# A change to a kernel

A Trainium2 kernel in Tile. Each change is traced through the code before it is run; then its result is given, and at the end why.

## The inputs

From the reference program:

~~~python
kernel_name = 'mk_gnn_resnorm_d1_gnn_r8_608c05'
~~~

The reference program's inputs, by name, type and shape:

~~~text
x: float32 [6250, 256]
src: int32 [200000]
dst: int32 [200000]
L0_gnn_W_gc: float32 [256, 256]
L0_gnn_b_gc: float32 [256]
L0_gnn_W_res: float32 [256, 256]
L0_gnn_b_res: float32 [256]
L0_gnn_Wg: float32 [256, 64]
L0_gnn_bg: float32 [64]
L0_gnn_w1: float32 [64, 256, 512]
L0_gnn_b1: float32 [64, 512]
L0_gnn_w2: float32 [64, 512, 256]
L0_gnn_b2: float32 [64, 256]
L0_gnn_gamma: float32 [256]
L0_gnn_beta: float32 [256]
~~~

## The kernel

This version passes the check below. Parts that the changes do not touch are left out, as marked.

~~~python
from contextlib import ExitStack
import concourse.bass as bass
import concourse.tile as tile
from concourse import mybir
from concourse.bass import ds
from concourse.masks import make_identity
from concourse._compat import with_exitstack
F32 = mybir.dt.float32
F32R = mybir.dt.float32r
BF16 = mybir.dt.bfloat16
FP16 = mybir.dt.float16
I32 = mybir.dt.int32
U16 = mybir.dt.uint16
# ... lines 14 to 20 left out
PSUM = bass.MemoryType.PSUM
DRAM = bass.MemoryType.DRAM
DVE_E = mybir.EngineType.DVE
# ... lines 24 to 26 left out
N = 6250
TP = 125
NT = N // TP
D = 256
# ... lines 31 to 36 left out
NGR = 1568
NGU = -(-NE // 128)
WIN = 128
WIDE = WIN + 4
ACW = N + WIN
# ... lines 42 to 44 left out
UNIT = 0.25
UNIT_CODE, CLASS_CODE = 13 << 2, 8 << 2
NU = -(-NT // 3)
# ... lines 48 to 53 left out
HAVE = [max(r for r, s in SIZES if s > 128 * k) for k in range(1, MOST)]
ENDS = [r + sum(min(r, h) for h in HAVE) for r in HAVE]
COLS = E + sum(HAVE)
FULL = CAP // 128
# ... lines 58 to 64 stand in the diff
SYNCED = mybir.DependencyInfo(mybir.DependencyClass.Sync, mybir.DependencyReason.DATA)
def _node(g):
    return N * min(1.0, g * 128 / NE) ** 2
def _plan():
# ... lines 69 to 74 left out
    def fits(g, k, w, n):
        return span(g + (n - 1) * k, k) <= w and spread(g, (n - 1) * k) + 1.0 + w <= WIDE and span(g, n * k) <= WIN
    def cost(k, w, n):
        te = (13.8 + n * k * (0.027 + 0.0071 * w)) / 0.83
        ve = (4.0 + n * (0.19 + k * (0.105 + 0.0089 * w))) / 0.8
        return max(te, ve, (8.5 + n * 0.35) / 0.83)
    dense, g, us = [], 0, 10.0
    while us < (NGU - g) * 1.45:
# ... lines 83 to 108 left out
DENSE, GATHER = _plan()
GD = GATHER[0][0]
ND = len(DENSE)
WMAX = max(c[2] for c in DENSE)
NPM = -(-max(c[3] for c in DENSE) // 8) * 8
NC = ND + len(GATHER)
PAIRS = 8
# ... lines 116 to 125 left out
def gnn_moe_kernel(ctx, tc, x_in, x_turned, src, dst, bases, nexts, firsts, parts, lasts, runs, W_gc, b_gc, W_res, b_res, Wg, bg, w1, b1, w2, b2,
                   gamma, beta, out):
    nc = tc.nc
    V, S, G, T = nc.vector, nc.scalar, nc.gpsimd, nc.tensor
    def floor_div(o, v, by):
        V.tensor_scalar(o, v, 1.0 / by, 0.5 / by - 0.5, op0=ALU.mult, op1=ALU.add)
        V.tensor_scalar(o, o, MAGIC, MAGIC, op0=ALU.add, op1=ALU.subtract)
# ... lines 133 to 142 left out
    def f32(ap):
        return ap.bitcast(F32)
# ... lines 145 to 151 left out
    const = ctx.enter_context(tc.tile_pool(name="const", bufs=1))
    ident = const.tile([128, 128], F32, name="ident")
    make_identity(nc, ident)
    iota_f = const.tile([128, 128], F32, name="iota_f")
    G.iota(iota_f, pattern=[[1, 128]], base=0, channel_multiplier=0,
           allow_small_or_imprecise_dtypes=True)
# ... lines 158 to 162 left out
    pidx = const.tile([128, 1], F32, name="pidx")
    G.iota(pidx, pattern=[[0, 1]], base=0, channel_multiplier=1,
           allow_small_or_imprecise_dtypes=True)
# ... lines 166 to 179 left out
    w_gc = picked.bitcast(F32)[:, :2 * D].rearrange("p (k d) -> p k d", k=2)
    with tc.tile_pool(name="edges", bufs=1) as ep, \
            tc.tile_pool(name="ps_s", bufs=1, space=PSUM) as ps_s, \
            tc.tile_pool(name="ps_g", bufs=1, space=PSUM) as ps_g, ExitStack() as later:
# ... lines 184 to 186 left out
        place_in = ep.tile([128, NQ * PAIRS], U16, name="place_in")
        floor_in = ep.tile([128, TP, 2], U16, name="floor_in")
        keyg = ep.tile([128, NGR - GD], FP16, name="keyg")
        okc = ep.tile([128, ND], F32, name="okc")
        places = ep.tile([ND, NPM], I32, name="places")
        base_i = ep.tile([1, NC], I32, name="base_i")
        step_i = ep.tile([1, ND], I32, name="step_i")
        shift = ep.tile([128, NC + 1], F32, name="shift")
        okd = ep.tile([128, 1], F32, name="okd")
        s_out = ep.tile([TP, NT], F32, name="s_out")
        some = ep.tile([1, 1], I32, name="some")
        redo = ep.tile([1, 1], I32, name="redo")
        wipe = ep.tile([1, 1], I32, name="wipe")
        redo_f = ep.tile([1, 1], F32, name="redo_f")
        some_f = ep.tile([1, 1], F32, name="some_f")
        def pairs(t, c0, n, m):
            return t[:, c0:c0 + n].rearrange("p (c r) -> p c r", r=2)[:, :, None, :] \
                .to_broadcast([128, n // 2, m, 2])
        def hot_pairs(o, t, c0, n, m):
            V.tensor_tensor(o, pairs(t, c0, n, m),
# ... lines 207 to 213 stand in the diff
            return pair_of[t // 2][:, t % 2, :]
        banks = [ps_s.tile([128, 512], F32, name=f"sm{i}") for i in range(2)]
        spare_bank = ps_g.tile([128, 512], F32, name="spare", tag="pg")
        def projected(t0, bank, w):
            to = bank[:TP, :].rearrange("p (u d) -> p u d", u=2)
            for u in range(2):
                for k in range(2):
                    T.matmul(to[:, u, :], quad_of[(t0 + u) // 4][:, (t0 + u) % 4, k, :], w[:, k, :], start=(k == 0), stop=(k == 1))
            return to
        manual = later.enter_context(ExitStack())
        manual.enter_context(tc.manual_schedule())
        nmis = ep.tile([128, 3], F32, name="nmis")
        held_by = nmis[:, 2:3]
        off_place = ep.tile([1, 1], F32, name="off_place")
        with tc.tile_pool(name="late", bufs=1) as lp, tc.tile_pool(name="both", bufs=2) as bp, \
                tc.tile_pool(name="deg", bufs=1) as dp, tc.tile_pool(name="hot", bufs=2) as hp, \
                tc.tile_pool(name="ps_deg", bufs=1, space=PSUM) as ps_deg, \
                tc.tile_pool(name="ps_a", bufs=2, space=PSUM) as ps_a:
# ... lines 232 to 240 left out
            srcf = dp.tile([128, NGR], F32, name="srcf")
            CG, NOW = 56, 64
            HEAD = 3 * CG
# ... lines 244 to 250 left out
            part = dp.tile([128, 2, ND], F32, name="part")
            G.dma_start(out=part, in_=parts.rearrange("p (k c) -> p k c", k=2))
# ... lines 253 to 255 left out
            G.dma_start(out=following[:, :GD], in_=nexts.to_broadcast([128, GD]))
            w_res = dp.tile([128, 2, D], F32, name="w_res")
            def x_quad(q):
                n = min(4, NT - 4 * q)
# ... lines 260 to 269 stand in the diff
            rows_w = dp.tile([128, 2, ND], F32, name="rows_w")
            a, wides = 0, []
            for c, (g0, k, w, n) in enumerate(DENSE):
                if c == ND - 1 or DENSE[c + 1][2] != w:
                    G.memset(wide[:, DENSE[a][0]:g0 + k * n], float(w - 1))
                    wides.append((DENSE[a][0], g0 + k * n, w))
                    S.activation(rows_w[:, 0, a:c + 1], ones[:, a:c + 1], AF.Copy, scale=float(w - 1))
                    a = c + 1
            S.activation(rows_w[:, 1, :], rows_w[:, 0, :], AF.Copy, scale=-1.0, bias=float(WIDE - 1))
# ... lines 279 to 282 left out
            G.tensor_scalar(held_by, pidx, float(NE % 128), float(NE // 128 - GD), op0=ALU.is_lt, op1=ALU.add)
            G.memset(zeros, 0.0)
            if GD % PAIRS:
# ... lines 286 to 331 left out
            run = dp.tile([128, NC], F32, name="run")
# ... lines 333 to 357 left out
            def off_windows():
                V.tensor_scalar(away[:, 1, :], okc, float(WIDE - 1), None, op0=ALU.is_gt)
                V.tensor_tensor(away[:, 3, :], first[:, 1:ND + 1], first[:, :ND], ALU.subtract)
                V.tensor_scalar(away[:, 3, :], away[:, 3, :], float(WIN - 1), None, op0=ALU.is_gt)
                V.tensor_tensor(away[:, 2, :], run[:, :ND], first[:, :ND], ALU.is_gt)
            def off_limits():
                V.tensor_tensor(limits[:, 0, :], limits[:, 0, :], run[0:1, :], ALU.is_gt)
                V.tensor_tensor(limits[:, 1, :], limits[:, 1, :], run[0:1, :], ALU.is_lt)
                V.tensor_reduce(off_place, limits.rearrange("p k c -> p (k c)"), AX.X, ALU.max)
            def placed():
# ... lines 368 to 370 left out
                pp = ps_a.tile([ND, 128], F32, name="pp", tag="pt")
                T.transpose(pp, clip, ident)
                V.tensor_tensor_scan(risen, ones[:ND, :NPM], pp[:, :NPM], 0.0, op0=ALU.mult, op1=ALU.max)
                V.tensor_copy(places, risen)
            degp = ps_deg.tile([128, LEVELS, 2], F32, name="degp")
            V.memset(degp, 0.0)
            def residual(t0):
                pr = projected(t0, ps_a.tile([128, 512], F32, name="pr"), w_res)
# ... lines 379 to 384 stand in the diff
                8: lambda: V.tensor_tensor(kd, dstf[:, :GD], base, ALU.subtract),
                10: lambda: V.scalar_tensor_tensor(kc, kd, 0.0, upmost, op0=ALU.max, op1=ALU.min),
                12: lambda: V.tensor_tensor(unfit, kc, kd, ALU.not_equal),
                16: lambda: S.activation(kd, unfit, AF.Copy, accum_out=nmis[:, 0:1]),
                17: lambda: S.activation(mf[:, :GD], unfit, AF.Copy, scale=-4.0 * FAR, bias=4.0 * FAR),
                18: lambda: V.tensor_scalar(past, keyg, 0.0, None, op0=ALU.is_ge),
                20: lambda: V.scalar_tensor_tensor(fit, keyg, float(WIN), past, op0=ALU.is_lt, op1=ALU.mult),
                21: lambda: S.activation(past, fit, AF.Copy, accum_out=nmis[:, 1:2]),
                22: lambda: S.activation(mf[:, GD:], fit, AF.Copy, scale=FAR),
                24: lambda: G.dma_start(out=mis_dram, in_=mf),
# ... lines 395 to 400 stand in the diff
                V.tensor_tensor(hot_row, pairs(code, c0, CG, LEVELS),
                                floors[:, None, :, :].to_broadcast([128, CG // 2, LEVELS, 2]), ALU.max)
                hot_col = hp.tile([128, CG // 2, NT, 2], BF16, name="hot_col")
                V.tensor_tensor(hot_col, pairs(hi_b, c0, CG, NT),
                                tiles_2[:, None, :, :].to_broadcast([128, CG // 2, NT, 2]), ALU.is_equal)
                bytes_of = hot_row.bitcast(FP8).rearrange("p c m (r b) -> p c m r b", r=2)
                if i == 2:
                    split(HEAD, NGR)
                    G.tensor_tensor(following[:, :GD], following[:, :GD], base, ALU.subtract)
                    V.scalar_tensor_tensor(upmost, following[:, :GD], 0.0, wide, op0=ALU.add, op1=ALU.min)
                    past_1 = kd_all.bitcast(BF16)
                    V.tensor_scalar(past_1, hi_b[:, :NQ * PAIRS], 2.0 * NU, None, op0=ALU.is_ge)
                    V.scalar_tensor_tensor(third, hi_b[:, :NQ * PAIRS], 4.0 * NU, past_1, op0=ALU.is_ge, op1=ALU.add, saturate=False)
                    class_in = upper.bitcast(BF16)[:, :NQ * PAIRS]
                    V.tensor_scalar(class_in, third, float(CLASS_CODE), float((1 << 8) + UNIT_CODE), op0=ALU.mult, op1=ALU.add)
                    V.scalar_tensor_tensor(place_in, lo_t[:, :NQ * PAIRS], 256.0, class_in, op0=ALU.mult, op1=ALU.add)
                    V.scalar_tensor_tensor(past_1, third, -2.0 * NU, hi_b[:, :NQ * PAIRS], op0=ALU.mult, op1=ALU.add)
                    for g, h, w in wides:
                        S.activation(wide[:, g:h], past_1[:, g:h], AF.Copy, scale=0.5 * w)
# ... lines 420 to 425 left out
                    nc.sync.dma_start(out=bgate, in_=bcast_rows(bg, TP))
                if i == 8:
                    G.tensor_tensor(bsum, bsum, bres, ALU.add)
                if i in masks:
# ... lines 430 to 441 stand in the diff
                    nc.scalar.dma_start(out=z_dram[6272:ACW, :], in_=zeros[:ACW - 6272, :])
                if i % 3 == 2 and 5 <= i <= 23:
                    r = (i - 2) // 3 * 7
                    nc.scalar.dma_start(out=z_dram[0:6272, :].rearrange("(p r) d -> p r d", p=128)[:, r - 7:r, :],
# ... lines 446 to 449 left out
                if i == 7:
                    S.activation(keyg[:, NGU - GD:], dstf[:, NGU:], AF.Copy)
                if i == NGR // CG - 1:
# ... lines 453 to 457 left out
            V.tensor_tensor(rise[:, 1:, :], dsb[:, 1:, :], dsb[:, :LEVELS - 1, :], ALU.subtract)
            V.tensor_mul(rise[:, 1:, :], rise[:, 1:, :], steps[:, :LEVELS - 1, :])
            level = dsb[:, 1:, 1]
            V.tensor_tensor(level, rise[:, 1:, 1], rise[:, :LEVELS - 1, 1], ALU.subtract)
# ... lines 462 to 468 stand in the diff
            V.tensor_scalar_max(s_out, pd, 1.0)
            S.activation(s_out, s_out, AF.Sqrt)
            off_windows()
            V.reciprocal(s_out, s_out)
# ... lines 473 to 476 left out
            V.tensor_scalar(okc, okc, pidx, None, op0=ALU.is_ge)
            pdm = ps_a.tile([128, 128], F32, name="pdm", tag="pt")
            T.transpose(pdm, bad.to_broadcast([128, 128]), ident)
            V.tensor_reduce(okd, pdm, AX.X, ALU.max)
            V.tensor_scalar(okd, okd, 0.0, None, op0=ALU.is_equal)
            V.tensor_scalar(okc, okc, okd, None, op0=ALU.mult)
            V.tensor_tensor(key[:, NOW:GD], kc[:, NOW:], wide[:, NOW:], ALU.add)
        V.tensor_scalar(below_b, iota_f[:TP, :TP], pidx[:TP], None, op0=ALU.is_gt, saturate=False)
        V.tensor_copy(ident_1[:, :TP], ident[:TP, :TP], saturate=False)
        V.tensor_scalar(ident_1[:, TP:], pidx[:TP], 0.0, None, op0=ALU.is_ge, saturate=False)
        def one_of(o, eb, n):
            V.tensor_tensor(o, eb[:, :, :, None].to_broadcast([TP, n, 2, E]),
                            iota_f[:TP, None, None, :E].to_broadcast([TP, n, 2, E]), ALU.is_equal)
        def ranked(o, tmp, pick, rk, n):
            first = V.tensor_tensor(tmp, pick, rk[:, :, None, :].to_broadcast([TP, n, 2, E]), ALU.mult).ins
            with nc.allow_low_precision(reason="whole numbers up to 124"):
# ... lines 493 to 497 left out
        with tc.tile_pool(name="xs", bufs=1) as xs, tc.tile_pool(name="hotg", bufs=2) as hg, \
                tc.tile_pool(name="res", bufs=1) as rsp, tc.tile_pool(name="rows", bufs=1) as rp, \
                tc.tile_pool(name="hotc", bufs=3) as hc, tc.tile_pool(name="cnt", bufs=1) as cp, \
# ... lines 501 to 508 stand in the diff
            NR = 8
            ring = []
            for i in range(NR):
                r = rp.tile([128, 2 * D + 2], F32R, name=f"r{i}")
# ... lines 513 to 518 stand in the diff
            def add_rows(pg, r, hot, first, last):
                T.matmul(pg, hot, r[:, D:], start=first, stop=False)
                T.matmul(pg[:, :D], hot, r[:, :D], start=False, stop=last)
            def rows_of(col, name):
                to = rsp.tile([WIN, WIN], F32, name=name)
                V.tensor_scalar(to, iota_f, shift[:, col:col + 1], None, op0=ALU.is_equal)
                return to
            def sums_done(res, c):
                row = nc.values_load(base_i[0:1, c:c + 1], engines=(SP_E,), min_val=0, max_val=N,
                                     skip_runtime_bounds_check_because="at most N")
                nc.sync.dma_start(out=z_dram[ds(row, WIN), :], in_=res)
            ends_met = {}
            live = {"carry": []}
# ... lines 532 to 550 stand in the diff
                if p not in held_rows:
                    return
                rows = held_rows.pop(p)
                bank = ps_c.tile([128, 512], F32, name="pc")[:TP].rearrange("p (u d) -> p u d", u=2)
# ... lines 555 to 562 stand in the diff
            def zero_rows(r):
                rows = y_dram[0:128 * YR, :].rearrange("(p r) d -> p r d", p=128)[:, r:r + 1, :] if r < YR else \
                    y_dram[128 * YR:2 * N, :].rearrange("(p r) d -> p r d", r=1)
                nc.sync.dma_start(out=rows, in_=h_dram[N:N + 1, :D].to_broadcast([rows.shape[0], D])
                                  .rearrange("p (r d) -> p r d", r=1))
            def left_edges():
# ... lines 569 to 571 left out
                pn = banks[1][0:1, :128]
                T.transpose(pn, nmis[:, 0:1], ident)
                spare = xs.tile([TP, 2], F32, name="s_in")
                nm, again = spare[0:1, 0:1], spare[0:1, 1:2]
                V.tensor_reduce(nm, pn, AX.X, ALU.max)
                V.tensor_scalar(again, nm, 1.0, off_place, op0=ALU.add, op1=ALU.max)
                V.tensor_scalar(redo_f, again, 1.0, None, op0=ALU.min)
                V.tensor_scalar(nm, nm, 1.0, float(NGU), op0=ALU.add, op1=ALU.mult)
# ... lines 580 to 589 stand in the diff
            def lo_of(q):
                if q < NQ:
                    lo = lo_bufs[q % 3]
                    V.tensor_tensor(lo[:, :, :TP, :], pairs(place_in, q * PAIRS, PAIRS, TP),
                                    floor_in[:, None, :, :].to_broadcast([128, PAIRS // 2, TP, 2]), ALU.max)
                    los[q] = lo.bitcast(WIDE8).rearrange("p c m (r b) -> p c m r b", r=2)
            def hot_of(q):
                if q < NQ:
                    m = NU * max(DENSE[groups[g][0]][2] for g in range(q * PAIRS, min(q * PAIRS + PAIRS, GD)))
                    hots[q] = hc.tile([128, PAIRS // 2, m, 2], BF16, name="hotk", padded_shape=[128, PAIRS // 2, NU * WMAX, 2])
                    hot_pairs(hots[q], key, q * PAIRS, PAIRS, m)
            making = {1: lo_of, 5: hot_of}
            def put_in(to, pc):
                return S.activation(to, pc, AF.Copy, scale=1.0 / UNIT)
            def apart(c, i, t0, t1):
                b, u = t0 // NU, t0 % NU
                each = words[c % 2].bitcast(U8).rearrange("p u (w f) -> p u w f", f=4)
                S.activation(counts[:, t0:t1, :], each[:TP, u:u + t1 - t0, :WIN, b], AF.Copy,
                             accum_out=read_sums[:, 6 * c + i:6 * c + i + 1])
# ... lines 609 to 656 stand in the diff
                if t % 12 == 7 and 0 <= 4 * (c - 1) + t // 12 <= YR:
                    zero_rows(4 * (c - 1) + t // 12)
                if t == 1:
                    nc.sync.dma_start(out=row_sums.bitcast(I32), in_=words[c % 2][TP:TP + 1, :, :WIN])
                if t == 24:
                    V.tensor_copy(row_sums, row_sums.bitcast(I32))
                if t == 30:
                    live["resd"] = rsp.tile([WIN, D + 2], F32, name="resd")
                    by = banks[(c + 1) % 2][:, 2 * D - 2:]
                    T.matmul(by, row_sums, two, start=True, stop=True)
                    S.activation(live["resd"][:, D:], by, AF.Copy, scale=ok)
                    S.copy(all_sums[:, c:c + 1], by[:, 0:1])
                if (c, t) == (ND - 1, 36):
                    read_right()
                if t == 3 and c:
                    taken(c - 1)
                if (c, t) == (ND - 1, NT - 1):
                    taken(c)
            def read_right():
# ... lines 676 to 678 left out
                bank = banks[ND % 2]
# ... lines 680 to 708 left out
            def x_make(z, xr, n, rows_x):
# ... lines 710 to 716 left out
                def scaled(u):
# ... lines 718 to 752 left out
            def x_rank(bank, n, toi, ranks, counted, picks):
# ... lines 754 to 765 left out
                def summed():
                    live["ranked"] = ranked(ranks, tmp, pick, bank[:TP, :n * E].rearrange("p (t e) -> p t e", t=n), n)
                def copied():
                    c = S.copy(counted, turned[:, :, TP]).ins
                    tc.add_manual_dep(c, live["ranked"].name, SYNCED, reason="one bank, one engine at a time")
                    S.copy(picks, turned[:, :, :TP], saturate=False)
# ... lines 772 to 782 left out
                    return
                live["x"] = (t0, *x_load(node_rows(z_dram, t0, 2), node_rows(r_dram, t0, 2), 2))
            def x_step(c, t):
                bank = banks[(c + 1) % 2]
# ... lines 787 to 793 stand in the diff
                if u in makes and live.get("steps"):
                    live["steps"].pop(0)()
                if u == turn:
                    now = live.pop("x", None)
                    if now:
                        live["xT"] = (now[0], x_turn(bank, now[2], 2))
                    if c and (c, t) != (ND - 1, 30):
                        x_next(c)
                if u == logits and "xT" in live:
                    x_logits(bank, live["xT"][1], 2)
                if u == tops[0] and "xT" in live:
                    t0 = live.pop("xT")[0]
                    live["steps"] = x_top(bank, 2, top[:, t0:t0 + 2, :], topi[:, t0:t0 + 2, :])
                    live["at_x"] = t0
                if u in tops and live.get("steps"):
                    live["steps"].pop(0)()
                if u == ranks[0] and "at_x" in live:
                    t0 = live.pop("at_x")
                    live["steps"] = x_rank(bank, 2, topi[:, t0:t0 + 2, :], rank_in[:, :, t0:t0 + 2],
                                           count_in[:, t0:t0 + 2], pick_t[:, t0:t0 + 2, :])
                for _ in range(ranks.count(u)):
                    if live.get("steps"):
                        live["steps"].pop(0)()
            def begin_rows():
                first_rows()
            def dense():
                made_of = 1
                cuts = [0, 9, NU, NU + 9, 2 * NU, 2 * NU + 8, NT]
# ... lines 822 to 831 left out
                g, n = 0, DENSE[0][1] * DENSE[0][3]
                for g in range(n):
                    yield 0.3, lambda g=g: count(g)
                    if g % 2 and made_of < NT:
                        yield 1.4, lambda t=made_of: both(t)
                        made_of += 2
                for p in range(6):
                    yield 0.0, lambda p=p: apart(0, p, cuts[p], cuts[p + 1])
# ... lines 840 to 853 stand in the diff
                                yield 0.0, lambda d=d, p=p: apart(d, p, cuts[p], cuts[p + 1])
                        if c == 0 and made_of <= NT + 1:
                            yield 1.4, lambda t=made_of: both(t)
                            made_of += 2
                            if made_of > NT + 1:
# ... lines 859 to 867 stand in the diff
            lead = sum(us for us, _ in work[:before_rows]) + LEAD
            every = (sum(us for us, _ in work) - lead - 5.0) / len(rows)
            batch = {}
            def hot_rows(n):
                if n >= len(rows):
                    return
                i, g = rows[n]
                m = min(HB, GATHER[i][0] + GATHER[i][1] - g)
                hot = hg.tile([128, HB, WIN], F32R, name="hot")
                V.tensor_tensor(hot[:, :m, :], keyg[:, g - GD:g - GD + m, None].to_broadcast([128, m, WIN]),
                                iota_f[:, None, :].to_broadcast([128, m, WIN]), ALU.is_equal)
                for u in range(m):
                    batch[n + u] = (hot[:, u, :], n + m if u == 0 else None)
            def gather(n):
                i, g = rows[n]
                g0, k = GATHER[i]
                if g == g0:
                    live["pg"] = ps_g.tile([WIN, D + 2], F32, name="pg", padded_shape=[WIN, 512])
                hot, further = batch.pop(n)
# ... lines 887 to 919 left out
            n_redo = nc.values_load(redo, min_val=0, max_val=1,
                                    skip_runtime_bounds_check_because="a flag")
            ge = later.enter_context(tc.tile_pool(name="gen", bufs=1))
            again = later.enter_context(tc.For_i(0, n_redo, 1))
            n_wipe = nc.values_load(wipe, min_val=0, max_val=1,
                                     skip_runtime_bounds_check_because="a flag")
            with tc.For_i(0, n_wipe, 1):
                for a, b in ((0, 6272), (6272, ACW)):
                    p = 128 if a == 0 else b - a
                    rows = z_dram[a:b, :].rearrange("(p r) d -> p r d", p=p)
                    nc.sync.dma_start(out=rows, in_=h_dram[N:N + 1, None, :D + 2].to_broadcast([p, (b - a) // p, D + 2]))
            n_groups = nc.values_load(some, min_val=0, max_val=NGU,
                                      skip_runtime_bounds_check_because="all groups or none")
            with tc.For_i(0, n_groups, 1) as gi:
# ... lines 934 to 962 left out
                n_win = nc.values_load(numi, min_val=0, max_val=N // WIN + 1,
                                       skip_runtime_bounds_check_because="counted from the node numbers")
                with tc.For_i(0, n_win, 1):
                    at = ge.tile([128, 1], F32, name="at")
# ... lines 967 to 971 left out
                    hot = hg.tile([128, WIN], F32R, name="hot_e", tag="hot", padded_shape=[128, HB * WIN])
# ... lines 973 to 978 left out
            with tc.For_i(0, NT, 1) as ti:
# ... lines 980 to 985 left out
                most = ge.tile([TP, 1, 2], F32, name="most")
# ... lines 987 to 1031 left out
    before = rt.tile([128, NT + 1], F32, name="before")
# ... lines 1033 to 1038 left out
    G.iota(dump, pattern=[[128, COLS]], base=2 * N + 1, channel_multiplier=1,
           allow_small_or_imprecise_dtypes=True)
# ... lines 1041 to 1070 left out
        S.activation(q_p, q, AF.Copy, scale=digit[:, j:j + 1])
# ... lines 1072 to 1100 left out
        V.scalar_tensor_tensor(idp, idf, 0.0, dump, op0=ALU.is_equal, op1=ALU.mult)
# ... lines 1102 to 1125 left out
    def bases(o, before, n, name):
        hi = rt.tile([128, n], F32, name=name + "_hi")
        floor_div(hi, before, 128)
        lo = rt.tile([128, n], F32, name=name + "_lo")
# ... lines 1130 to 1136 left out
    def slots(o, n, ranks):
# ... lines 1138 to 1142 left out
        carry = past[:, :, o:o + n]
        V.tensor_scalar(carry, s, 128.0, None, op0=ALU.is_ge)
# ... lines 1145 to 1218 left out
        V.max(out=best[:, t, :], in_=logit[:, t, :])
        V.max_index(out=besti[:, t, :], in_max=best[:, t, :], in_values=logit[:, t, :])
# ... lines 1221 to 1224 left out
    both = rt.tile([TP, NB, E], BF16, name="both")
# ... lines 1226 to 1253 left out
    V.scalar_tensor_tensor(scr, own_p, own, lower, op0=ALU.is_equal, op1=ALU.mult, accum_out=place)
# ... lines 1255 to 1257 left out
        V.scalar_tensor_tensor(first_b, place, float(h), first_b if k else place, op0=ALU.min, op1=ALU.add)
    first_m = rt.tile([128, 2], BF16, name="first_m")
    V.tensor_scalar(first_m, part_of, first_b, None, op0=ALU.mult)
# ... lines 1261 to 1266 left out
    T.matmul(order_p, number, at_place, start=True, stop=True)
# ... lines 1268 to 1274 left out
        V.scalar_tensor_tensor(lack, past, float(c), lack if k else blk, op0=ALU.is_ge, op1=ALU.add)
    col = rt.tile([TP, 2, NT], F32, name="col")
    V.scalar_tensor_tensor(col, past, 1.0, blk, op0=ALU.add, op1=ALU.add)
    V.scalar_tensor_tensor(col, lack, float(MOST), col, op0=ALU.is_lt, op1=ALU.mult)
# ... lines 1279 to 1290 left out
    def layer_weights(at, engines=(SP_E,)):
        er = nc.values_load(at, engines=engines, min_val=0, max_val=E - 1,
                            skip_runtime_bounds_check_because="an expert")
# ... lines 1294 to 1296 left out
    def layer_bias(at, er=None):
        if er is None:
            er = nc.values_load(at, engines=(DVE_E,), min_val=0, max_val=E - 1,
                                skip_runtime_bounds_check_because="an expert")
# ... lines 1301 to 1306 left out
    def second_weights(at):
        er = nc.values_load(at, engines=(SP_E,), min_val=0, max_val=E - 1,
                            skip_runtime_bounds_check_because="an expert")
# ... lines 1310 to 1343 left out
    V.tensor_scalar(g1, g2, 1.0, None, op0=ALU.add)
# ... lines 1345 to 1370 left out
    with tc.tile_pool(name="ex", bufs=2) as xp, \
            tc.tile_pool(name="ps_t", bufs=1, space=PSUM) as ps_t, \
            tc.tile_pool(name="ps_h", bufs=4, space=PSUM) as ps_h, \
            tc.tile_pool(name="ps_y", bufs=2, space=PSUM) as ps_y:
        written = []
        def free_of_last(w):
            written.append(w)
            if len(written) > AHEAD:
                for u in written[-AHEAD:-1]:
                    tc.declare_no_dep(w, u, reason="different rows of y_dram")
                tc.add_manual_dep(w, written[-AHEAD - 1].name, SYNCED, reason="the fourth write before")
# ... lines 1382 to 1432 left out
            py = ps_y.tile([128, D], F32, name="py")
# ... lines 1434 to 1442 left out
                py = ps_y.tile([128, D], F32, name="py")
# ... lines 1444 to 1454 left out
        def columns(tab, e):
# ... lines 1456 to 1459 left out
        def slotted():
            rows = [rows_in(columns(ids, e), slots_of_turn[e]) for e in range(EARLY)]
            xgTs = [turned_in(rows[0], slots_of_turn[0])]
            for e in range(-1, E):
# ... lines 1464 to 1472 left out
                if e >= 0:
                    alone = turns[e] not in beside and turns[e] not in beside.values()
                    to = columns(dest, e)
# ... lines 1476 to 1482 left out
                if e % 4 == 0 and e < NT:
                    xs = x[:, e:min(e + 4, NT), :]
# ... lines 1485 to 1504 left out
        with tc.manual_schedule(engines={PE_E, ACT_E, DVE_E, SP_E}):
# ... lines 1506 to 1508 left out
        n_left = nc.values_load(nleft, min_val=0, max_val=1,
                                skip_runtime_bounds_check_because="a flag")
        with tc.For_i(0, n_left, 1), tc.tile_pool(name="all", bufs=1) as ap:
            with tc.For_i(0, E, 1) as r:
# ... lines 1513 to 1524 left out
                with tc.For_i(0, FULL, 1) as i:
                    idc = xp.tile([128, 1], I32, name="idc")
                    V.tensor_copy(idc, ids8[:, ds(i, 1)])
                    to = xp.tile([128, 1], I32, name="toc")
# ... lines 1529 to 1531 left out
    with tc.tile_pool(name="fin", bufs=1) as fp, tc.tile_pool(name="gat", bufs=7) as gp, \
            tc.tile_pool(name="fl", bufs=2) as fl, \
            tc.tile_pool(name="ps_m", bufs=1, space=PSUM) as ps_m, \
            tc.tile_pool(name="ps_f", bufs=6, space=PSUM) as ps_f, tc.manual_schedule():
# ... lines 1536 to 1568 left out
        scale = fp.tile([TP, D], F32, name="scale")
        V.scalar_tensor_tensor(scale, pv, 1.0 / N, msq, op0=ALU.mult, op1=ALU.subtract)
        V.tensor_scalar(scale, scale, 0.0, BN_EPS, op0=ALU.max, op1=ALU.add)
# ... lines 1572 to 1578 left out
        part = {}
# ... lines 1580 to 1584 left out
        def scaled(t0, n):
            xs = x[:, t0:t0 + n, :]
# ... lines 1587 to 1606 left out
        def rows_out(t0, n):
# ... lines 1608 to 1611 left out
            here = n - n * 2 // 5 if t0 < NT - 4 else n // 2
# ... lines 1613 to 1628 left out
def kernel(**inputs):
# ... lines 1630 to 1636 left out
    def put(name, a):
        arrays[f"in_{name}_dram"] = a
        args.append(nc.dram_tensor(f"in_{name}_dram", a.shape, _mybir.dt.from_np(a.dtype), kind="ExternalInput").ap())
# ... lines 1640 to 1676 left out
~~~

## The check

Each version is built for the chip and then run in the instruction-level simulator with its race detector on. The run must end, and the outputs must be finite and agree with the reference within bounds. A version can fail by a data race, a semaphore race, a deadlock, NaN or inf, wrong values, a read of memory that it has not written, or a refusal by the build. The simulator fills memory that was never written with NaN and refuses most reads of bytes that still belong to an earlier tile. Tile gives a tile its slot at its first write; tiles of one tag take their slots in the order in which the code first writes them, while other ready work may be reordered; a deadlock over slots is found when the kernel is built.

## Change 1, to the kernel above

~~~diff
--- before.py
+++ after.py
@@ -58,7 +58,7 @@
 STEP = 16384.0
 AHEAD = 4
 EARLY = 4
-OPENING, SECOND = 48, 80
+OPENING, SECOND = 48, 112
 LEVELS = 64
 def _place(r):
     return r + sum(min(r, h) for h in HAVE), 1 + sum(r < h for h in HAVE), next(s for a, s in SIZES if r < a)
@@ -207,7 +207,14 @@
                             iota_2[:, None, :m, :].to_broadcast([128, n // 2, m, 2]), ALU.is_equal)
         QUADS = -(-NT // 4)
         KEPT = NT // 2 - QUADS
-        pair_of = {p: ep.tile([TP, 2, 2 * D], F32R, name=f"h{p}", tag=f"h{p}") for p in range(KEPT)}
+        EARLY_P = KEPT
+        early_p = [ep.tile([TP, 2, 2, D], F32, name=f"p{j}", tag=f"h{j}") for j in range(EARLY_P // 2)]
+        pair_of = {}
+        def new_pair(p):
+            to = p + EARLY_P // 2 if p < KEPT - EARLY_P // 2 else p - KEPT + EARLY_P // 2 if p < KEPT else p
+            pair_of[p] = ep.tile([TP, 2, 2 * D], F32R, name=f"h{p}", tag=f"h{to}")
+        for p in range(KEPT - EARLY_P // 2):
+            new_pair(p)
         quad_of = [ep.tile([128, 4, 2, TP], F32, name=f"x{q}", tag=f"h{KEPT + q}", padded_shape=[128, 4, 2, 128])
                    for q in range(QUADS)]
         def hrow(t):
@@ -260,10 +267,11 @@
                 nc.sync.dma_start(out=quad_of[q][:, :n], in_=x_turned[:, 8 * q * TP:(8 * q + 2 * n) * TP]
                                   .rearrange("p (t k n) -> p t k n", t=n, k=2))
             x_quad(0)
+            nc.sync.dma_start(out=w_gc, in_=W_gc.rearrange("(k p) d -> p k d", p=128))
+            x_quad(1)
             nc.sync.dma_start(out=w_res, in_=W_res.rearrange("(k p) d -> p k d", p=128))
-            for q in range(1, QUADS):
+            for q in range(2, QUADS):
                 x_quad(q)
-            nc.sync.dma_start(out=w_gc, in_=W_gc.rearrange("(k p) d -> p k d", p=128))
             wide = dp.tile([128, GD], FP16, name="wide")
             upmost = dp.tile([128, GD], FP16, name="upmost")
             past = upmost[:, :NGR - GD]
@@ -379,6 +387,10 @@
                 rx = bp.tile([TP, 2, D], F32, name="rx")
                 S.copy(rx, pr)
                 node_dma(nc.sync, False, rx, node_rows(r_dram, t0, 2))
+            def ahead_of_degrees(p):
+                pr = projected(2 * p, ps_a.tile([128, 512], F32, name="pr"), w_gc)
+                S.copy(early_p[p // 2][:, p % 2], pr)
+            jobs = {-1: range(0, 1), 0: range(1, 4), 2: range(4, EARLY_P - 1), NGR // CG - 2: range(EARLY_P - 1, EARLY_P)}
             dstf = lp.tile([128, NGR], F32, name="dstf", tag="dst")
             mf = lp.tile([128, NGR], F32, name="mf", tag="b")
             masks = {
@@ -395,6 +407,8 @@
             }
             off = [(S.activation, (keyg[:, g0 - GD:g0 - GD + k], dstf[:, g0:g0 + k], AF.Identity),
                     neg[:, ND + c:ND + c + 1]) for c, (g0, k) in enumerate(GATHER)]
+            for p in jobs[-1]:
+                ahead_of_degrees(p)
             for i in range(NGR // CG):
                 c0 = i * CG
                 hot_row = hp.tile([128, CG // 2, LEVELS, 2], U16, name="hot_row")
@@ -430,12 +444,18 @@
                     masks[i]()
                 if i == 10:
                     placed()
+                if i == 2:
+                    for p in jobs[2]:
+                        ahead_of_degrees(p)
                 for c in range(CG):
                     r = c % 2
                     T.matmul(degp[64 * r:64 * r + NT], hot_col[:, c // 2, :, r],
                              bytes_of[:, c // 2, :, r, :], start=(c0 + c < 2), stop=(c0 + c >= NGR - 2))
                 if 0 < i <= NT // 2:
                     residual(2 * i - 2)
+                if i != 2:
+                    for p in jobs.get(i, ()):
+                        ahead_of_degrees(p)
                 if i == 5:
                     for k in range(2):
                         nc.scalar.dma_start(out=h_dram[N:N + 1, k * D:(k + 1) * D], in_=zeros[0:1, :D])
@@ -462,7 +482,6 @@
             degs = dp.tile([128, LEVELS - 1, 2], F32, name="degs")
             V.tensor_tensor(degs[:, :, 0], level, rise[:, 1:, 0], ALU.add)
             V.tensor_tensor(degs[:, :, 1], level, rise[:, 1:, 0], ALU.subtract)
-            firsts_p = [projected(0, banks[1], w_gc), projected(2, spare_bank, w_gc)]
             pd = ps_a.tile([TP, NT], F32, name="pd", tag="pt")
             T.matmul(pd, degs.rearrange("p l b -> p (l b)")[:, :TP], fold, start=True, stop=True)
             off_parts()
@@ -501,8 +520,22 @@
                 tc.tile_pool(name="ps_c", bufs=5, space=PSUM) as ps_c:
             words = [cp.tile([128, NU, WIDE], I32, name=f"words{i}") for i in range(2)]
             counts = cp.tile([TP, NT, WIN], F32R, name="counts")
-            for i, a, b, clear in ((0, 0, 9, V), (0, 9, NU, G), (1, 0, NU, G)):
-                clear.memset(words[i][:, a:b, :], 0)
+            lo_bufs = [hc.tile([128, PAIRS // 2, 128, 2], U16, name=f"lo{i}", bufs=1) for i in range(3)]
+            for lo in lo_bufs:
+                G.memset(lo[:, :, TP:, :], 0)
+                G.memset(lo[:, :, TP:TP + 1, :], UNIT_CODE)
+            after = xs.tile([TP, 2, D + 2], F32, name="z")[:, 0, :TP]
+            G.tensor_scalar(after, iota_f[:TP, :TP], -1.0, pidx[:TP], op0=ALU.add, op1=ALU.is_equal)
+            HB = 4
+            back = hg.tile([128, HB, WIN], F32R, name="hot")[:TP, 0, :TP]
+            G.tensor_tensor(back, ident[:TP, :TP], after, ALU.subtract)
+            for p in range(1, EARLY_P, 2):
+                for u in range(2):
+                    one = early_p[p // 2][:, 1, u, :]
+                    G.tensor_scalar(one, one, s_out[:, 2 * p + u:2 * p + u + 1], None, op0=ALU.mult)
+                if p == 1:
+                    for clear, a, b in ((V, 0, 9), (G, 9, NU)):
+                        clear.memset(words[0][:, a:b, :], 0)
             read_sums = cp.tile([TP, 6 * ND], F32, name="read_sums")
             all_sums = cp.tile([WIN, ND], F32, name="all_sums")
             unread = ep.tile([128, 1], F32, name="unread")
@@ -513,6 +546,7 @@
                 G.memset(f32(r[:, 2 * D:2 * D + 1]), 1.0)
                 G.memset(f32(r[:, 2 * D + 1:]), 0.0)
                 ring.append(r)
+            G.memset(words[1], 0)
             def fetch(r, idx):
                 G.indirect_dma_start(out=f32(r[:, :2 * D]), out_offset=None, in_=h_dram[:, :],
                                      in_offset=bass.IndirectOffsetOnAxis(ap=idx, axis=0))
@@ -532,19 +566,22 @@
             stages = [counts.rearrange("p t w -> p (t w)")[:, i * 2 * D:(i + 1) * 2 * D] for i in range(NT * WIN // (2 * D))]
             stages += [r[:TP, :2 * D] for r in ring]
             held_rows = {}
-            HB = 4
-            after = xs.tile([TP, 2, D + 2], F32, name="z")[:, 0, :TP]
-            G.tensor_scalar(after, iota_f[:TP, :TP], -1.0, pidx[:TP], op0=ALU.add, op1=ALU.is_equal)
-            back = hg.tile([128, HB, WIN], F32R, name="hot")[:TP, 0, :TP]
-            G.tensor_tensor(back, ident[:TP, :TP], after, ALU.subtract)
             def halves(t):
-                ps = firsts_p[t // 2] if t < 4 else projected(t - 1, (banks[1], spare_bank)[t // 2 % 2], w_gc)
+                p = t // 2
+                ps = early_p[p // 2][:, p % 2] if p < EARLY_P else projected(t - 1, (banks[1], spare_bank)[p % 2], w_gc)
+                scaled = p < EARLY_P and p % 2
                 rows = held_rows[t // 2] = [stages[(u - NT) % len(stages)] for u in (t - 1, t)]
                 for u in range(2):
-                    S.activation(rows[u][:, :D], ps[:, u, :], AF.Copy, scale=s_out[:, t - 1 + u:t + u])
+                    if scaled:
+                        S.copy(rows[u][:, :D], ps[:, u, :])
+                    else:
+                        S.activation(rows[u][:, :D], ps[:, u, :], AF.Copy, scale=s_out[:, t - 1 + u:t + u])
                 for u in range(2):
-                    V.scalar_tensor_tensor(rows[u][:, D:], ps[:, u, :], s_out[:, t - 1 + u:t + u], f32(rows[u][:, :D]),
-                                           op0=ALU.mult, op1=ALU.subtract)
+                    if scaled:
+                        G.tensor_tensor(rows[u][:, D:], ps[:, u, :], f32(rows[u][:, :D]), ALU.subtract)
+                    else:
+                        V.scalar_tensor_tensor(rows[u][:, D:], ps[:, u, :], s_out[:, t - 1 + u:t + u],
+                                               f32(rows[u][:, :D]), op0=ALU.mult, op1=ALU.subtract)
                 for u in range(2):
                     node_dma(nc.sync, False, f32(rows[u]), h_dram[(t - 1 + u) * TP:(t + u) * TP, :])
             def steps_of(p):
@@ -555,8 +592,8 @@
                 for u in range(2):
                     for k in range(2):
                         T.matmul(bank[:, u, :], back, rows[u][:, k * D:(k + 1) * D], start=(k == 0), stop=(k == 1))
-                if p >= KEPT:
-                    pair_of[p] = ep.tile([TP, 2, 2 * D], F32R, name=f"h{p}", tag=f"h{p}")
+                if p not in pair_of:
+                    new_pair(p)
                 S.copy(pair_of[p][:, :, :D], bank)
                 V.tensor_tensor(pair_of[p][:, :, D:], bank, f32(pair_of[p][:, :, :D]), ALU.subtract)
             YR = 2 * N // 128
@@ -580,10 +617,6 @@
                 V.tensor_scalar(some_f, nm, float(NGU), None, op0=ALU.min)
             groups = [(c, j, i) for c, (g0, k, w, n) in enumerate(DENSE) for j in range(n) for i in range(k)]
             hots, los = {}, {}
-            lo_bufs = [hc.tile([128, PAIRS // 2, 128, 2], U16, name=f"lo{i}", bufs=1) for i in range(3)]
-            for lo in lo_bufs:
-                G.memset(lo[:, :, TP:, :], 0)
-                G.memset(lo[:, :, TP:TP + 1, :], UNIT_CODE)
             row_sums = cp.tile([NU, WIN], F32R, name="row_sums")
             two = cp.tile([NU, 2], F32R, name="two")
             G.memset(f32(two), 1.0)
@@ -609,48 +642,61 @@
             def count(g):
                 c, j, i = groups[g]
                 g0, k, w, n = DENSE[c]
+                r = g % PAIRS
                 if i == 0:
-                    live["pc"] = ps_c.tile([128, 512], F32, name="pc")
-                r = g % PAIRS
-                pc = live["pc"][:, :NU * w]
-                T.matmul(pc, los[g // PAIRS][:, r // 2, :, r % 2, 0], hots[g // PAIRS][:, r // 2, :NU * w, r % 2],
+                    if j == 0:
+                        live["adds"], live["carry"], live["puts"], live["ended"] = [], [], [], []
+                    most = most_of(c)
+                    if j % most == 0:
+                        live["bank"] = ps_c.tile([128, 512], F32, name="pc")
+                    live["pc"] = live["bank"][:, j % most * NU * w:(j % most + 1) * NU * w]
+                T.matmul(live["pc"], los[g // PAIRS][:, r // 2, :, r % 2, 0], hots[g // PAIRS][:, r // 2, :NU * w, r % 2],
                          start=(i == 0), stop=(i == k - 1))
                 if i == k - 1:
                     if j % 8 == 0:
                         _, live["at"] = nc.values_load_multi_w_load_instructions(
                             places[c:c + 1, j:j + 8], engines=(ACT_E, DVE_E), min_val=0, max_val=WIDE - w,
                             skip_runtime_bounds_check_because="clipped to what the window leaves")
-                    carried(1)
-                    at, pc = live["at"][j % 8], pc.rearrange("p (u w) -> p u w", w=w)
-                    if j == 0:
-                        live["adds"], live["carry"], live["puts"] = [], [], []
-                    if c == 0 and j == 0:
-                        live["puts"].append(put_in(words[0][:, :, :w], pc).ins)
-                    else:
-                        if j == 0:
-                            step = nc.values_load(step_i[0:1, c:c + 1], engines=(DVE_E,), min_val=0, max_val=WIN - 1,
-                                                  skip_runtime_bounds_check_because="clipped to the window")
-                            put = put_in(words[c % 2][:, :, 1:w], pc[:, :, 1:])
-                            to, had = words[c % 2][:, :, 0:1], words[(c - 1) % 2][:, :, ds(step, 1)]
-                        else:
-                            put = put_in(words[c % 2][:, :, 1:][:, :, ds(at, w - 1)], pc[:, :, 1:])
-                            to = had = words[c % 2][:, :, ds(at, 1)]
-                        for a in live["adds"]:
-                            tc.declare_no_dep(put.ins, a, reason="other columns of the window")
-                        live["carry"].append((to, pc[:, :, 0:1], had, j))
-                        live["puts"].append(put.ins)
+                    live["ended"].append((j, live["at"][j % 8], live["pc"].rearrange("p (u w) -> p u w", w=w)))
+                    if j % most_of(c) == most_of(c) - 1 or j == n - 1:
+                        copied_in(c)
                 if r in making:
                     making[r](g // PAIRS + 2)
                 if i == k - 1 and j == n - 1:
                     carried(0)
+            def most_of(c):
+                return min(3, 512 // (NU * DENSE[c][2]))
+            def copied_in(c):
+                w, bank = DENSE[c][2], []
+                carried(1)
+                for j, at, pc in live["ended"]:
+                    if c == 0 and j == 0:
+                        live["puts"].append(put_in(words[0][:, :, :w], pc).ins)
+                        continue
+                    if j == 0:
+                        step = nc.values_load(step_i[0:1, c:c + 1], engines=(DVE_E,), min_val=0, max_val=WIN - 1,
+                                              skip_runtime_bounds_check_because="clipped to the window")
+                        put = put_in(words[c % 2][:, :, 1:w], pc[:, :, 1:])
+                        to, had = words[c % 2][:, :, 0:1], words[(c - 1) % 2][:, :, ds(step, 1)]
+                    else:
+                        put = put_in(words[c % 2][:, :, 1:][:, :, ds(at, w - 1)], pc[:, :, 1:])
+                        to = had = words[c % 2][:, :, ds(at, 1)]
+                    for a in live["adds"]:
+                        tc.declare_no_dep(put.ins, a, reason="other columns of the window, another bank")
+                    bank.append((to, pc[:, :, 0:1], had))
+                    live["puts"].append(put.ins)
+                live["carry"].append((bank, len(live["puts"])))
+                live["ended"] = []
             def carried(but):
                 while len(live["carry"]) > but:
-                    to, more, had, j = live["carry"].pop(0)
-                    add = V.scalar_tensor_tensor(to, more, 1.0 / UNIT, had, op0=ALU.mult, op1=ALU.add).ins
-                    tc.add_manual_dep(add, live["puts"][j].name, SYNCED, reason="its bank, and the column of the part in front")
-                    for a in live["puts"][j + 1:]:
-                        tc.declare_no_dep(add, a, reason="columns behind it")
-                    live["adds"].append(add)
+                    bank, upto = live["carry"].pop(0)
+                    for to, more, had in bank:
+                        add = V.scalar_tensor_tensor(to, more, 1.0 / UNIT, had, op0=ALU.mult, op1=ALU.add).ins
+                        tc.add_manual_dep(add, live["puts"][upto - 1].name, SYNCED,
+                                          reason="its bank, and the column of the part in front")
+                        for a in live["puts"][upto:]:
+                            tc.declare_no_dep(add, a, reason="columns behind it, another bank")
+                        live["adds"].append(add)
             def multiply(c, t):
                 sm, ok = banks[c % 2], okc[:, c:c + 1]
                 T.matmul(sm, counts[:, t, :], hrow(t), start=(t == 0), stop=(t == NT - 1))
@@ -787,7 +833,7 @@
                 twice = c >= ND - 2
                 u = (t - 4) % 20 if twice else t - 4
                 makes, turn, logits, tops, ranks = ((0, 2, 4, 5), 6, 9, (10, 11, 12, 13), (14, 14, 15, 17, 19)) if twice else \
-                    ((0, 2, 4, 6), 9, 19, (22, 24, 26, 27), (28, 29, 32, 36, 39))
+                    ((0, 2, 4, 6), 11, 20, (23, 25, 26, 27), (28, 29, 32, 36, 39))
                 if u == 0 and "x" in live:
                     t0, z, xr = live["x"]
                     live["steps"] = x_make(z, xr, 2, node_rows(x_dram, t0, 2))
@@ -840,14 +886,24 @@
                 todo = {}
                 for c in range(1, ND):
                     g0, k, w, n = DENSE[c]
-                    us = max(0.03 + 0.0071 * w, (n * (0.19 + k * (0.105 + 0.0089 * w)) / 0.85 - 9.0) / (n * k))
                     for j in range(n):
                         at = 1 + j * 34 // n if c == 1 else NT * (c - 2) + 35 + j * NT // n
-                        todo.setdefault(at, []).extend((us, g) for g in range(g0 + j * k, g0 + j * k + k))
+                        for g in range(g0 + j * k, g0 + j * k + k):
+                            if g % PAIRS == 0 or g == g0:
+                                run = todo.setdefault(at, [])
+                            run.append(g)
+                def spent(c):
+                    if c >= ND:
+                        return 13.0, 5.0
+                    g0, k, w, n = DENSE[c]
+                    return 13.9 + n * k * (0.02 + 0.0071 * w), 5.0 + n * (0.19 + k * (0.105 + 0.0089 * w))
+                def step_us(c):
+                    te, ve = (0.7 * a + 0.3 * b for a, b in zip(spent(c + 1), spent(c + 2)))
+                    return max(te / 0.83, ve / 0.78) / NT
                 for c in range(ND):
                     for t in range(NT):
-                        for us, g in todo.get(NT * c + t, []):
-                            yield us, lambda g=g: count(g)
+                        for g in todo.get(NT * c + t, []):
+                            yield 0.0, lambda g=g: count(g)
                         for at, p in ((41, 0), (43, 1), (46, 2), (48, 3), (51, 4), (54, 5)):
                             d = c + 1 if at < NT else c
                             if t == at % NT and 0 < d < ND:
@@ -859,9 +915,9 @@
                                 yield 0.0, begin_rows
                         if c == 0 and t == 45:
                             yield 0.0, lambda: left_edges()
-                        yield 0.22, lambda c=c, t=t: multiply(c, t)
+                        yield step_us(c), lambda c=c, t=t: multiply(c, t)
                         if 4 <= t < 44:
-                            yield 0.04, lambda c=c, t=t: x_step(c, t)
+                            yield 0.0, lambda c=c, t=t: x_step(c, t)
             work = list(dense())
             rows = [(i, g) for i, (g0, k) in reversed(list(enumerate(GATHER))) for g in range(g0, g0 + k)]
             before_rows = next(i for i, (_, run) in enumerate(work) if run is begin_rows)
~~~

### Trace

1. Hunks in order.
- `SECOND` 80 to 112.
- `EARLY_P = KEPT`; new F32 tiles `early_p` on tags `h0..`; `new_pair` remaps tags.
- DMA order: `w_gc` earlier, `w_res` after `x_quad(1)`.
- New `ahead_of_degrees` (`ps_a` tag `pr`, writes `early_p`), table `jobs`.
- `jobs[-1]` before the degree loop; `jobs[2]` before the `degp` matmuls, the others after them.
- `firsts_p` removed (`banks[1]`, `spare_bank`).
- `lo_bufs`, `after`, `back` moved up; GpSimd scales odd pairs in place; `words` memsets moved.
- `halves` reads `early_p`, with a GpSimd subtract into `rows[u][:, D:]`.
- `steps_of` calls `new_pair`.
- `count` packs up to three groups in one `ps_c` bank; `copied_in` and `carried` work per bank.
- `x_step` constants; `todo` regrouped, `step_us` times.

2. Tags. NT = 50, QUADS = 13, KEPT = 25 − 13 = 12, EARLY_P = 12. `early_p[0..5]` take `h0..h5`. Pairs 0..5 take `h6..h11`; pairs 6..11 take p − 12 + 6 = `h0..h5`; pairs 12..24 keep `h12..h24`, shared with the quads. Both tile kinds are 2·2·256·4 = 4096 bytes per partition, so the tags do not grow.

3. Slot deadlock? Pair 6 needs `h0`. `early_p[0]` holds projections 0 and 1, last read in `halves` for p = 1. Pair 11 needs `h5`, released after `halves` for p = 11, and `steps_of(11)` consumes `held_rows[11]`, which that call creates. In general pair 6+j needs `halves(2j+1)` done, and 2j+1 ≤ 6+j for j ≤ 5. Pair 12 needs quad 0 (tiles 0..3), read by the early projections and `residual`, all in the first block. No cycle forms.

4. Coverage of `early_p`. `jobs` gives p = 0; 1..3; 4..10; and 11 at key 1568 // 56 − 2 = 26. The loop runs i = 0..27, so all twelve are written, each `[:, p % 2]` half by `S.copy`. `w_gc` is loaded before `jobs[-1]` in program order, and every quad DMA is traced before the loop. Projection 10 reads tiles 20, 21, quad 5. `residual(0)` at i = 1 follows the `w_res` load. `pr` rotates over two slots, each released by its ScalarE copy.

5. Scaling. For odd p, `G.tensor_scalar(one, one, s_out[:, 2p+u])` is SBUF only, with a [125,1] pointer. In `halves`, t is odd, p = t // 2 and t − 1 = 2p, so column t − 1 + u equals 2p + u. Odd p < 12 takes the copy path, even p scales as before; each is scaled once. `s_out` is final after `V.reciprocal` in the earlier block.

6. Operand legality in `halves`. `rows[u]` is a slice of `counts` or of a ring tile, both F32R. `G.tensor_tensor(rows[u][:, D:], ps[:, u, :], f32(...), ALU.subtract)` runs only when `scaled`, so `ps` is `early_p` in SBUF and GpSimd stays off PSUM, as the Trainium skill (GPSIMD Engine Reference) requires. Is an F32R output legal on GpSimd? The printed `G.tensor_tensor(back, ident..., after, ALU.subtract)` has the same opcode, engine and F32R output, and builds. The preceding GpSimd writer of `early_p` touches the same partitions, so the same Q7 core reads what it wrote, and Tile tracks the tile. Values: high part the F32R copy, low part the difference, as on the other path.

7. Moved initialisers. `words[0]` is cleared in columns 0..9 and 9..NU at p == 1, `words[1]` wholly after the ring memsets; both precede `count` in program order. `lo_bufs` rows TP.. are set before `lo_of`. `after` is read by `back` at once, so the `z` slot frees early. `HB` is defined before its use.

8. Bank packing. NU = 17. `most_of` = min(3, 512 // (17w)): w ≤ 10 gives 3, w 11..15 gives 2, w 16..30 gives 1. Three groups at w = 10 end at column 510 ≤ 512. Does a later `start=True` spoil an earlier group? The Trainium skill (PSUM — Partial Sum Buffer) says the first matmul clears bits over the bank, not data. Group j runs i = 0..k−1 to its end before group j+1 starts, so no group in that bank is open when the bits clear, and its sums stay readable. With the new `todo`, a run is appended to the list of an earlier or equal `at`, keeping g ascending within one window.

9. Order across windows. Window c's last list is at or before 50(c−2)+35+(n−1)·50//n ≤ 50(c−2)+84; window c+1 begins at 50(c−2)+85 with a fresh run, since `g == g0`. For c = 1 the keys stay in 1..34 and c = 2 starts at 35. Work only moves earlier, and never before its window's first key, so the `apart` calls at 41..54 keep their relation to it.

10. Bank readers. ScalarE puts are emitted only once the bank's last matmul is traced. The VectorE adds of that bank wait on `puts[upto − 1]`, the bank's last put, SYNCED; the skill's PSUM page gives ScalarE a strict FIFO queue, so the earlier puts of the bank precede it. No add overlaps a put on the same bank. `declare_no_dep(add, puts[upto:])` covers later banks only. For c = 0, j = 0 the `continue` still records the put, so `upto` counts it.

11. `carried(1)` timing. At bank B: carry holds [B−2, B−1], adds of B−2 are emitted, then puts of B, declared free of all earlier adds. Those adds read tiles B−2 or older; slot reuse over five `ps_c` slots goes through tile release. At most B−1, B and the next bank are live, plus `steps_of`'s one. At j = n − 1, `copied_in` then `carried(0)` empties the list before the reset at the next j = 0.

12. Column race in `words`? Add j touches column `at_j`; puts of later banks write `at_j' + 1` onward, with `risen` a running maximum, so `at_j' ≥ at_j` and the columns differ. Within a bank, put j covers `at_j+1..at_j+w−1`, put j+1 overwrites the overlap later, as before, and add j+1 follows both. An add from an earlier bank cannot be overwritten by a later put. The add at j = 0 reads `words[(c−1) % 2]`, now delayed up to two banks but inside window c, before window c+1 writes it.

13. Registers. `live["at"][j % 8]` is captured at group end. A bank such as j = 6, 7, 8 spans the reload at j = 8, so two batches of eight are live; the old code also carried j = 7 past that load on VectorE. On ScalarE the overlap is new, and the Trainium skill does not say how many registers exist.

14. `SECOND` and the `x_step` turns. The uses of `SECOND` are left out. The turn at u = 11 is t = 15, logits t = 24, tops t = 27..31, ranks from t = 32; `multiply` writes `by` in that bank at t = 30. It wrote between tops before as well (t = 26..31), in columns 510..511 of one tracked tile. The order make, turn, logits, tops, ranks holds.

15. Weighing. No printed line yields a certain fault. The riskiest new access is the VectorE add reading a bank shared by three groups while ScalarE copies, closed by `tc.add_manual_dep(add, live["puts"][upto - 1].name, SYNCED, ...)`. Residual risk lies in the dropped dependencies, the retimed gathers and the unseen use of `SECOND`. The forecast is a pass.

Verdict before the run: it passes the check (chance of passing: 66 in 100).

### Result

The version passed the check.

## Why change 1 passed

A near version failed with a data race:

~~~text
PsumBankConflict: PSUM bank conflict (core 0): DVE READ(pc_3310) and the earlier Activation READ(pc_3310) both use PSUM bank 7, partitions 0-31, and nothing orders them: the earlier instruction is Activation instruction #207 and engine DVE is only synchronized with Activation instructions through #205.
Prior Instruction I-3368 : ACT Activation wait:S[PE_49]>=2043 out=[dt.int32@words1_2485_set:R[Activation_tmp_26917][[2244, 128], [132, 17], [1, 5]]] in=[dt.float32@pc_3310_set+205:[[512, 128], [6, 17], [1, 5]], 0, 4, 0] func=ActivationFunctionType.Copy  update:S[Activation_49]++1
[cut]
~~~

From that version to this one:

~~~diff
--- before.py
+++ after.py
@@ -645,10 +645,11 @@
                 r = g % PAIRS
                 if i == 0:
-                    here = j % min(3, 512 // (NU * w))
-                    if here == 0:
+                    if j == 0:
+                        live["adds"], live["carry"], live["puts"], live["ended"] = [], [], [], []
+                    most = most_of(c)
+                    if j % most == 0:
                         live["bank"] = ps_c.tile([128, 512], F32, name="pc")
-                    live["pc"] = live["bank"][:, here * NU * w:(here + 1) * NU * w]
-                pc = live["pc"]
-                T.matmul(pc, los[g // PAIRS][:, r // 2, :, r % 2, 0], hots[g // PAIRS][:, r // 2, :NU * w, r % 2],
+                    live["pc"] = live["bank"][:, j % most * NU * w:(j % most + 1) * NU * w]
+                T.matmul(live["pc"], los[g // PAIRS][:, r // 2, :, r % 2, 0], hots[g // PAIRS][:, r // 2, :NU * w, r % 2],
                          start=(i == 0), stop=(i == k - 1))
                 if i == k - 1:
@@ -657,35 +658,44 @@
                             places[c:c + 1, j:j + 8], engines=(ACT_E, DVE_E), min_val=0, max_val=WIDE - w,
                             skip_runtime_bounds_check_because="clipped to what the window leaves")
-                    carried(4)
-                    at, pc = live["at"][j % 8], pc.rearrange("p (u w) -> p u w", w=w)
-                    if j == 0:
-                        live["adds"], live["carry"], live["puts"] = [], [], []
-                    if c == 0 and j == 0:
-                        live["puts"].append(put_in(words[0][:, :, :w], pc).ins)
-                    else:
-                        if j == 0:
-                            step = nc.values_load(step_i[0:1, c:c + 1], engines=(DVE_E,), min_val=0, max_val=WIN - 1,
-                                                  skip_runtime_bounds_check_because="clipped to the window")
-                            put = put_in(words[c % 2][:, :, 1:w], pc[:, :, 1:])
-                            to, had = words[c % 2][:, :, 0:1], words[(c - 1) % 2][:, :, ds(step, 1)]
-                        else:
-                            put = put_in(words[c % 2][:, :, 1:][:, :, ds(at, w - 1)], pc[:, :, 1:])
-                            to = had = words[c % 2][:, :, ds(at, 1)]
-                        for a in live["adds"]:
-                            tc.declare_no_dep(put.ins, a, reason="other columns of the window")
-                        live["carry"].append((to, pc[:, :, 0:1], had, j))
-                        live["puts"].append(put.ins)
+                    live["ended"].append((j, live["at"][j % 8], live["pc"].rearrange("p (u w) -> p u w", w=w)))
+                    if j % most_of(c) == most_of(c) - 1 or j == n - 1:
+                        copied_in(c)
                 if r in making:
                     making[r](g // PAIRS + 2)
                 if i == k - 1 and j == n - 1:
                     carried(0)
+            def most_of(c):
+                return min(3, 512 // (NU * DENSE[c][2]))
+            def copied_in(c):
+                w, bank = DENSE[c][2], []
+                carried(1)
+                for j, at, pc in live["ended"]:
+                    if c == 0 and j == 0:
+                        live["puts"].append(put_in(words[0][:, :, :w], pc).ins)
+                        continue
+                    if j == 0:
+                        step = nc.values_load(step_i[0:1, c:c + 1], engines=(DVE_E,), min_val=0, max_val=WIN - 1,
+                                              skip_runtime_bounds_check_because="clipped to the window")
+                        put = put_in(words[c % 2][:, :, 1:w], pc[:, :, 1:])
+                        to, had = words[c % 2][:, :, 0:1], words[(c - 1) % 2][:, :, ds(step, 1)]
+                    else:
+                        put = put_in(words[c % 2][:, :, 1:][:, :, ds(at, w - 1)], pc[:, :, 1:])
+                        to = had = words[c % 2][:, :, ds(at, 1)]
+                    for a in live["adds"]:
+                        tc.declare_no_dep(put.ins, a, reason="other columns of the window, another bank")
+                    bank.append((to, pc[:, :, 0:1], had))
+                    live["puts"].append(put.ins)
+                live["carry"].append((bank, len(live["puts"])))
+                live["ended"] = []
             def carried(but):
                 while len(live["carry"]) > but:
-                    to, more, had, j = live["carry"].pop(0)
-                    add = V.scalar_tensor_tensor(to, more, 1.0 / UNIT, had, op0=ALU.mult, op1=ALU.add).ins
-                    tc.add_manual_dep(add, live["puts"][j].name, SYNCED, reason="its bank, and the column of the part in front")
-                    for a in live["puts"][j + 1:]:
-                        tc.declare_no_dep(add, a, reason="columns behind it")
-                    live["adds"].append(add)
+                    bank, upto = live["carry"].pop(0)
+                    for to, more, had in bank:
+                        add = V.scalar_tensor_tensor(to, more, 1.0 / UNIT, had, op0=ALU.mult, op1=ALU.add).ins
+                        tc.add_manual_dep(add, live["puts"][upto - 1].name, SYNCED,
+                                          reason="its bank, and the column of the part in front")
+                        for a in live["puts"][upto:]:
+                            tc.declare_no_dep(add, a, reason="columns behind it, another bank")
+                        live["adds"].append(add)
             def multiply(c, t):
                 sm, ok = banks[c % 2], okc[:, c:c + 1]
~~~

The riskiest place was `count`, which now packs up to `min(3, 512 // (NU * w))` groups into one `ps_c` bank that both ScalarE (`put_in`) and VectorE (the adds in `carried`) read. The Trainium skill (PSUM — Partial Sum Buffer) gives the rule: two engines on one bank and quadrant at once collide, even read against read on disjoint columns. The message agrees.

The near version kept the per-group ordering: wait on `live["puts"][j]`, then `declare_no_dep` for `live["puts"][j + 1:]`. That was safe in the original kernel because every group took its own `pc` tile, so later puts read other banks. With packing, they read the same bank. I-3368 reads `pc_3310` at +205 with `[6, 17], [1, 5]`, so w = 6 and 2·17·6 + 1 = 205: the third group's put, #207. DVE was synchronized only through #205, so the unnamed DVE read is the add of an earlier group of that bank, the first or the second; the printed message does not say which.

This version emits a bank's puts together in `copied_in`. Every add of the bank waits on `live["puts"][upto - 1]`, the bank's last put, and `declare_no_dep` covers only `live["puts"][upto:]`, which are later banks. Neither version was run on a chip; that page reports status 1004 and wrong reads for such a collision.

The trace in hindsight. The forecast was right. Step 10 decided it, and step 15 named the wait on `live["puts"][upto - 1]`, the line the near version lacked. 

Step 14 rested on the left-out uses of `SECOND`. Step 12 took the content of `places` from `risen`, with `clip` left out. Step 6 closed the F32R output on GpSimd by a line of the passing code.

The build settles step 13's register doubt and step 6's operand doubt. The simulator run settles the dropped dependencies, the retimed gathers and `SECOND` for these inputs, not for the chip.

To carry over. When a change packs several matmul groups into one PSUM bank read by both ScalarE and VectorE, recheck each manual dependency and each `declare_no_dep` written for one group per bank. Where such a `declare_no_dep` leaves the other engine's later accesses to that bank unordered, one engine's reads must be ordered against all of them (here by a wait for the last), not only against the access to the same group's columns.
